# A change to a kernel

A Trainium2 kernel in raw Bass. Each change is traced through the code before it is run; then its result is given, and at the end why.

## The inputs

From the reference program:

~~~python
kernel_name = 'mk_gnn_resnorm_d4_gnn_r8_a47b42'
~~~

The reference program's inputs, by name, type and shape:

~~~text
x: float32 [6250, 96]
src: int32 [106250]
dst: int32 [106250]
edge_attr_17: float32 [106250, 17]
edge_attr_32: float32 [106250, 32]
L0_gnn_W1_msg: float32 [96, 96]
L0_gnn_W1_edge: float32 [32, 96]
L0_gnn_W1_root: float32 [96, 96]
L0_gnn_b1: float32 [96]
L0_gnn_W2_msg: float32 [96, 96]
L0_gnn_W2_edge: float32 [32, 96]
L0_gnn_W2_root: float32 [96, 96]
L0_gnn_b2: float32 [96]
L1_gnn_W1: float32 [96, 17]
L1_gnn_b1: float32 [96]
L1_gnn_W2: float32 [96, 96]
L1_gnn_b2: float32 [96]
L1_gnn_Ws: float32 [96, 96]
L1_gnn_bs: float32 [96]
L1_gnn_Wn: float32 [96, 96]
L1_gnn_bn: float32 [96]
L3_gnn_weight: float32 [96, 96]
L3_gnn_bias: float32 [96]
~~~

## The kernel

This version passes the check below. Parts that the changes do not touch are left out, as marked.

~~~python
from contextlib import ExitStack
import concourse.bass as bass
from concourse import mybir
F32 = mybir.dt.float32
BF16 = mybir.dt.bfloat16
I32 = mybir.dt.int32
I16 = mybir.dt.int16
ALU = mybir.AluOpType
ACT = mybir.ActivationFunctionType
AX = mybir.AxisListType
N, E, D = 6250, 106250, 96
DE32 = 32
COPIES = (0, 64, 96)
PART_AT = (0, 64, 96)
P = 128
QT = 4
Q = QT * P
CT = 4 * QT
CHUNK = CT * P
PAIRS = -(-E // (2 * CHUNK))
EP = PAIRS * 2 * CHUNK
TILES = EP // P
QUARTERS = 8 * PAIRS
STORES = (PAIRS, PAIRS + 3)
GT = 5
GROUPS = 10
GPAIRS = GROUPS // 2
NT = GT * GROUPS
NP = NT * P
GN = GT * P
GF = GT * D
SPLIT_AT = {2: (1, 0, 0), 3: (1, 0, 1), 4: (1, 0, 2), 6: (1, 1, 0), 7: (1, 1, 1), 0: (0, 1, 2)}
# ... lines 33 to 38 left out
SPARSE = 3
# ... lines 40 to 42 left out
WINDOW, WINDOWS = 8, 16
HALF = WINDOW * WINDOWS // 2
HI = 49
# ... lines 46 to 53 left out
BUILT = 25
# ... lines 55 to 66 stand in the diff
    tables = [nc.dram_tensor(f"table{p}", [NP, D], F32).ap() for p in range(PASSES)]
    rows = nc.dram_tensor("scanned_rows", [EP + 1, D], F32).ap()
    keep_sum_d = nc.dram_tensor("keep_sum_d", [1, EP], BF16).ap()
    keep_max_d = nc.dram_tensor("keep_max_d", [1, EP], BF16).ap()
# ... lines 71 to 74 left out
    ordered_ea = {EDGE32: nc.dram_tensor("ordered_ea32_t", [DE32, EP], F32).ap(),
                  EDGE17: nc.dram_tensor("ordered_ea17_t", [DE32, EP], F32).ap()}
    ordered_src = nc.dram_tensor("ordered_src_t", [P, TILES], I32).ap()
    ordered_dst = nc.dram_tensor("ordered_dst", [1 + EP], I32).ap()
# ... lines 79 to 84 stand in the diff
    out_v = out.rearrange("(t p) f -> p t f", p=P)
    bn_dim = nc.vector.BN_STATS_DIM
    ctx = ExitStack()
    with ctx:
        def sb(name, shape, dt=F32, at=None):
            return (at or ctx).enter_context(nc.sbuf_tensor(name, shape, dt))
        def sem(name, at=None):
            return (at or ctx).enter_context(nc.semaphore(name))
        x_sb = sb("x_sb", [P, NT, D])
        r_sb = sb("r_sb", [P, NT, D])
        agg = sb("agg", [P, 2, GT, D])
        node = sb("node", [P, 2, GT, D])
# ... lines 97 to 108 left out
        ids = sb("ids", [P, 2, TILES], I32)
        part = sb("part", [P, TILES], I32)
        lo = {k: sb(f"lo_{k}", [P, TILES], BF16) for k in ("dst", "src")}
        hi = {k: sb(f"hi_{k}", [P, TILES], BF16) for k in ("dst", "src")}
        flag = sb("flag", [P, TILES])
# ... lines 114 to 120 left out
        roots = sb("roots", [P, 3, NT])
        dis, inn, outn = norms[:, 0, :], norms[:, 1, :], norms[:, 2, :]
        dis2 = sb("dis2", [P, NT])
# ... lines 124 to 131 stand in the diff
        start_at = sb("start_at", [P, NT], I32)
        start_ix = sb("start_ix", [GATHERED, SETS], I32)
        key_ix = sb("key_ix", [GATHERED, SETS, KEY_READS], I32)
        zero_row = sb("zero_row", [1, D])
        falls = sb("falls", [P, 1])
        nearest = sb("nearest", [P, 1])
# ... lines 138 to 140 left out
        W = {}
# ... lines 142 to 147 left out
        with ExitStack() as sparse:
            src_ix = sb("src_ix", [P, 2, CT], I32, sparse)
            gath = sb("gath", [P, 2, CT, D], at=sparse)
            hid = sb("hid", [D + 1, 2, Q], at=sparse)
            scan = sb("scan", [D + 1, 2, CHUNK], at=sparse)
            back = sb("back", [P, 2, CT * D], at=sparse)
            hot_lo = sb("hot_lo", [P, 2, 2, QT, P], BF16, sparse)
            hot_hi = sb("hot_hi", [P, 2, 2, QT, NT], BF16, sparse)
            with ExitStack() as of_general:
# ... lines 157 to 167 left out
                one_lo = sb("one_lo", [P, P], at=of_general)
                one_lo_t = sb("one_lo_t", [P, P], at=of_general)
                one_hi = sb("one_hi", [P, NT], at=of_general)
                place = sb("place", [P, NT], at=of_general)
                rank = sb("rank", [P, 1], at=of_general)
                found = sb("found", [P, 1], at=of_general)
                to = sb("to", [P, 1], I32, of_general)
# ... lines 175 to 181 stand in the diff
                with ExitStack() as at_second:
                    key_got = sb("key_got", [GATHERED, SETS, KEY_READS, ROW_EDGES, 2], at=at_second)
                adj = sb("adj", [P, 2, HALF, HI], BF16, of_fast)
# ... lines 185 to 190 stand in the diff
        banks = ctx.enter_context(nc.psum_tensor("banks", [P, 8, 512], F32))
        back_ps = [banks[:, b, 0:QT * D] for b in (0, 1)]
        w_ps = [banks[:, b, 0:QT * D] for b in (2, 3)]
        turn_ps = [banks[0:D, b, :] for b in (4, 5)]
        hid_ps = [banks[0:D, b, :] for b in (6, 7)]
# ... lines 196 to 200 left out
        node_turn_ps = banks[0:D, 2:4, :].rearrange("p b c -> p (b c)")[:, 0:GN]
# ... lines 202 to 204 left out
        before_ps = banks[:, 2, 0:2 * NT]
        lines_ps = banks[:, 2, 0:2 * P]
# ... lines 207 to 213 stand in the diff
        s_near = sem("s_near")
        of_general = ExitStack()
        s_falls = sem("s_falls")
# ... lines 217 to 240 left out
        s_const = sem("s_const")
# ... lines 242 to 248 left out
        s_ea = [sem(f"s_ea{b}") for b in (0, 1)]
        s_keep = [sem(f"s_keep{b}") for b in (0, 1)]
        s_gath = [sem(f"s_gath{k}") for k in range(8)]
        s_hid_ps = sem("s_hid_ps")
        s_hid = sem("s_hid")
# ... lines 254 to 258 left out
        s_w = sem("s_w")
        s_msg = sem("s_msg")
        s_turn = sem("s_turn")
# ... lines 262 to 264 left out
        s_rows = [sem(f"s_rows{b}") for b in (0, 1)]
# ... lines 266 to 271 stand in the diff
        s_roots = sem("s_roots")
        def in_parts(name, *which):
            return {n: sem(f"{name}_{n}", of_general if n > SPARSE else ctx) for n in which}
        s_end_ix = in_parts("s_end_ix", 1, 2, 3, 4, 5, 6)
        s_agg = {n: [sem(f"s_agg{b}_{n}", of_general if n > SPARSE else ctx) for b in (0, 1)] for n in (1, 2, 3, 4, 5, 6)}
# ... lines 277 to 302 left out
        s_window_out = sem("s_window_out")
# ... lines 304 to 333 left out
        def over_groups(eng, *stages):
            def step(i, b, known):
                for stage, lag in stages:
                    g = 2 * i + b - lag if known else None
                    if not known or 0 <= g < GROUPS:
                        stage(i + (b - lag) // 2, (b - lag) % 2, known and g < 2)
            for s in range(4):
                step(s // 2, s % 2, True)
            with eng.Fori(2, GPAIRS) as i:
                step(i, 0, False)
                step(i, 1, False)
            for s in range(GROUPS, GROUPS + max(lag for _, lag in stages)):
                step(s // 2, s % 2, True)
        def edge_columns(i, k):
            c = DE32 * (2 * (i % 2) + k // 4)
            return ea_of[c:c + DE32, k % 4 * Q:k % 4 * Q + Q], lambda n: w_edge_of[c:c + DE32, n, :]
        def pair_loaded(p, i):
            return PAIRS // 2 * p + i // 2 + 1
        def under(i, k, n):
            return type(i) is int and 8 * i + k < n
# ... lines 354 to 380 left out
        def _(sp):
# ... lines 382 to 412 left out
            with sp.If(is_general > 0):
# ... lines 414 to 440 left out
                for p in range(PASSES):
                    keep_d = keep_max_d if IS_MAX[p] else keep_sum_d
                    def loads_of_pair(i, first, last):
                        for b in (0, 1):
# ... lines 445 to 468 left out
                            sp.dma_start(keep[:, b, :], keep_d[0:1, at].to_broadcast([D, CHUNK])).then_inc(s_keep[b], 16)
# ... lines 470 to 473 left out
            with sp.Else():
                for n, w in enumerate((w_l0_edge1, w_l0_edge2, w_edge_in)):
# ... lines 476 to 483 stand in the diff
                            if KIND[p] == EDGE17:
# ... lines 485 to 497 stand in the diff
                        nodes(p)
                def load_adjacency(n, t, j):
                    place, a = HI * n + 3 * t + j, (n + j) % ABUFS
                    if n > 0 or type(t) is not int or t > 0:
                        sp.wait_ge(d_mm, place - 2)
                        sp.sem_inc(s_passed, 1)
                    sp.dma_start(adj_in[:, a, :, :].rearrange("p c h -> p (c h)"),
                                 adjacency[bass.ds(3 * t + j, 1), :, :, :, :].rearrange("o p a c h -> (o p) (a c h)"))\
# ... lines 506 to 512 stand in the diff
                    with sp.Fori(1, TRIOS) as t:
# ... lines 514 to 519 left out
        def _(pool):
            pool.memset(ident[:, :], 1.0)
# ... lines 522 to 528 stand in the diff
            pool.tensor_copy(iota_key[:, :], first_keys())
            pool.tensor_copy(iota_b[:, :], iota_i[:, :]).then_inc(s_const, 1)
            pool.affine_select(out=ident[:, :], in_=ident[:, :], compare_op=ALU.is_equal, fill=0.0, base=0,
                               pattern=[[-1, P]], channel_multiplier=1).then_inc(s_const, 1)
            pool.affine_select(out=upper[:, :], in_=upper[:, :], compare_op=ALU.is_ge, fill=0.0, base=0,
                               pattern=[[1, P]], channel_multiplier=-1).then_inc(s_const, 1)
            pool.wait_ge(s_order, 1)
            def nodes(p):
                n = p + 1
                for b in (0, 1):
                    pool.wait_ge(s_rows[b], 16 * (STORES[b] * (p + 1) + b))
                def gather_ends(i, b, first):
                    if not first:
                        pool.wait_ge({2: s_nturn, 5: s_node}.get(p, s_agg_used)[n], 2 * i + b - 1)
                    pool.wait_ge(s_end_ix[n], 2 * i + b + 1)
                    pool.sem_inc(s_passed, 1)
                    for t in range(GT):
                        pool.indirect_dma_start(
                            agg[:, b, t, :], None, rows[:, :],
                            bass.IndirectOffsetOnAxis(ap=end_ix[:, b, t:t + 1], axis=0),
                        ).then_inc(s_agg[n][b], 16)
                over_groups(pool, (gather_ends, 0))
# ... lines 551 to 580 left out
            with pool.Else():
                pool.wait_ge(s_ids, 32)
                for p in range(SPARSE):
                    for b in (0, 1):
                        pool.wait_ge(s_table[p][b], 16 * GPAIRS)
                    def gather_pair(i, first, last):
                        for b in (0, 1):
                            for k in range(4):
                                if not first and KIND[p] == EDGE17:
                                    pool.wait_ge(s_msg, 8 * i + 4 * b + k - 7)
                                elif not first:
                                    pool.wait_ge(s_turn, QUARTERS * p + 8 * i + 4 * b + k - 7)
                                for t in range(QT * k, QT * k + QT):
                                    n = CT * (2 * i + b) + t
                                    pool.indirect_dma_start(
                                        gath[:, b, t, :], None, tables[p][:, :],
# ... lines 597 to 603 stand in the diff
                        for g in range(SETS):
# ... lines 605 to 610 left out
        def _(pe):
# ... lines 612 to 630 left out
            def settle():
                pe.wait_ge(s_first_weights, 32)
                pe.wait_ge(s_ones_row, 1)
                for g in range(GROUPS):
# ... lines 635 to 641 stand in the diff
                    pe.wait_ge(s_deg, 1)
                    pe.matmul(prefix_ps[:, 0:NT], upper[:, :], deg[:, :], start=True, stop=True)
# ... lines 644 to 658 stand in the diff
                    pe.wait_ge(s_nt[n], 2 * i + b + 1)
# ... lines 660 to 669 left out
                stages = {0: [(turn_nodes, 0), (multiply_r, 1), (multiply_y, 0)],
# ... lines 671 to 677 stand in the diff
                pe.wait_ge(s_y[0], GROUPS)
                with pe.Fori(0, QUARTERS) as q:
# ... lines 680 to 701 left out
                    def hidden(i, k):
                        b, at = k // 4, k % 4 * Q
                        if at == 0:
                            pe.wait_ge(s_part[2], 2 * i + b + 1)
                        if not under(i, k, 2):
                            pe.wait_ge(s_hid, 8 * i + k - 1)
                        for n in range(3):
                            m = pe.matmul(hid_ps[k % 2], w_parts[n][:, :], parts[:, b, at:at + Q],
                                          start=n == 0, stop=n == 2)
                        m.then_inc(s_hid_ps, 1)
# ... lines 712 to 726 left out
                    def turn(i, k):
                        if KIND[p] == PLAIN:
                            pe.wait_ge(s_gath[k], 16 * QT * (PAIRS * p + i + 1))
                        else:
                            pe.wait_ge(s_msg, base + 8 * i + k + 1)
                        if not under(i, k, 2):
                            pe.wait_ge(s_scan, base + 8 * i + k - 1)
                        for t in range(QT):
                            if KIND[p] == PLAIN:
                                rows_in = gath[:, k // 4, QT * (k % 4) + t, :]
                            else:
                                rows_in = msg[:, k % 2, t * D:(t + 1) * D]
                            m = pe.transpose(turn_ps[k % 2][:, t * P:(t + 1) * P], rows_in, ident[:, :])
                        m.then_inc(s_turn, 1)
# ... lines 741 to 784 left out
            with pe.Else():
                settle()
# ... lines 787 to 831 stand in the diff
                        g8 = (k - LAG) % 8
                        b, g = g8 // 4, g8 % 4
                        pe.wait_ge(s_scan, base + 8 * i + k - LAG + 1)
                        if not (first and k < LAG + 2):
                            pe.wait_ge(s_evac, base + 8 * i + k - LAG - 1)
# ... lines 837 to 840 left out
                    def count(i, k, first, last):
# ... lines 842 to 845 left out
                        for s in (0, 1):
                            for t in range(QT):
                                m = pe.matmul(hists_ps[s], hot_lo[:, h, s, t, :], hot_hi[:, h, s, t, :],
                                              start=first and k == 2 and t == 0, stop=last and k == 1 and t == QT - 1,
                                              skip_group_check=True)
                        m.then_inc(s_hist, 1)
                    def count_windows(i, k):
                        if p == 0:
                            return
                        for j in (0, 1):
                            n = WINDOWS * BUILT * (p - 1) + WINDOWS * i + 2 * k + j
                            pe.wait_ge(s_window_hot, n + 1)
                            if not (p == 1 and under(i, k, 1)):
                                pe.wait_ge(s_window_out, n - 1)
                            for a in range(KEY_TILES):
# ... lines 861 to 866 stand in the diff
                            if c >= 1:
# ... lines 868 to 886 left out
                        turn_keys()
# ... lines 888 to 902 stand in the diff
                                count_windows(i + (k - 1) // 8, (k - 1) % 8)
                            turn(i, k)
# ... lines 905 to 958 left out
        def _(act):
            act.dma_start(part[:, :], dst_now).then_inc(s_seq, 16)
# ... lines 961 to 966 stand in the diff
                   .then_inc(s_y[0], 1)
            act.dma_start(ids[:, 0, :], dst_t).then_inc(s_ids, 16)
            act.dma_start(ids[:, 1, :], src_t).then_inc(s_ids, 16)
# ... lines 970 to 1038 left out
            with act.If(is_general > 0):
# ... lines 1040 to 1048 left out
                for p in range(PASSES):
                    base = QUARTERS * p
                    def hidden_relu(i, k):
                        act.wait_ge(s_hid_ps, 8 * i + k + 1)
                        if not under(i, k, 2):
                            act.wait_ge(s_w, base + 8 * i + k - 1)
                        act.activation(hid[0:D, k % 2, :], hid_ps[k % 2], ACT.Relu, bias=W["edge_in_b"][:, 0:1])\
                           .then_inc(s_hid, 1)
# ... lines 1057 to 1106 left out
                    nodes(p)
            with act.Else():
# ... lines 1109 to 1119 stand in the diff
                        g8 = (k - LAG) % 8
# ... lines 1121 to 1124 left out
                        act.wait_ge(s_back, base + 8 * i + k - LAG + 1)
# ... lines 1126 to 1133 left out
                    def take_windows(i, k):
                        half, tile = k // 4, BUILT * (p - 1) + i
                        for j in (0, 1):
                            n = WINDOWS * tile + 2 * k + j
                            if k % 4 == 0 and j == 0 and not (p == 1 and under(i, 0, 1)):
                                act.wait_ge(s_adj[half], 16 * tile)
                            act.wait_ge(s_window_mm, n + 1)
                            at = WINDOW * ((2 * k + j) % (WINDOWS // 2))
                            act.activation(adj[:, half, at:at + WINDOW, :].rearrange("p d h -> p (d h)"), window_ps[j], ACT.Copy)\
                               .then_inc(s_window_out, 1)
                        if k % 4 == 3:
                            act.wait_ge(s_window_out, WINDOWS * tile + 2 * k + 2)
                            act.dma_start(adjacency[bass.ds(tile, 1), :, half, :, :].rearrange("o p c h -> (o p) (c h)"),
                                          adj[:, half, :, :].rearrange("p c h -> p (c h)")).then_inc(s_adj[half], 16)
# ... lines 1148 to 1157 left out
                    if p == 1:
                        for g in range(SETS):
                            act.wait_ge(s_key_turn, g + 1)
# ... lines 1161 to 1173 stand in the diff
                    all_pairs(pair, leave_lines if p == 0 else None)
                    for k in range(LAG):
                        evacuate(PAIRS, k, False)
                    if p == 0:
# ... lines 1178 to 1180 left out
                        act.dma_start(window_at.rearrange("o (t m) -> (o m) t", m=WINDOWS), start_at[0:P:WINDOW, :],
                                      allow_slow_non_contiguous=True)\
# ... lines 1183 to 1189 left out
                    def stage(i, b, w):
                        act.wait_ge(d_var[n], 2 * i + b + 1)
                        act.activation(dev[:, b, 0:w], mean_var[:, b, 0:w, 1], ACT.Sqrt, bias=eps[:, 0:1]).then_inc(d_dev[n], 1)
# ... lines 1193 to 1215 left out
                def leave_turned(i, b, w):
# ... lines 1217 to 1220 left out
                    act.activation(node_t[0:D, b, 0:w * P], dense_turn_ps[:, 0:w * P], ACT.Copy).then_inc(d_nt, 1)
                over_units(act, 4, (deviation(1), 0), (normalise_x, 0))
                over_units(act, 4, (deviation(2), 1), (normalise_y, 1), (leave_turned, 0))
# ... lines 1224 to 1229 stand in the diff
            ve.memset(node_t[D:D + 1, :, :], 1.0).then_inc(s_const, 1)
            ve.wait_ge(s_seq, 32)
# ... lines 1232 to 1244 stand in the diff
            ve.tensor_scalar(general[:, :], falls_ps, 0.5, None, ALU.is_gt).then_inc(s_order, 1)
# ... lines 1246 to 1298 left out
            def nodes(p, dense=False):
# ... lines 1300 to 1370 left out
                def factors(i, b, first):
# ... lines 1372 to 1374 left out
                    ve.scalar_tensor_tensor(shift[:, b, :], mean_var[:, b, :, 0], -1.0, rstd[:, b, :],
                                            ALU.mult, ALU.mult).then_inc(s_rstd[n], 1)
                def parts_zero(i, b, first):
                    ve.wait_ge(s_y[n], 2 * i + b + 1)
                    into_parts(bass.ds((2 * i + b) * GT, GT), GT, 0).then_inc(d_r[0], 1)
# ... lines 1380 to 1386 stand in the diff
                                  4: [(hop, 0), (factors, 0)],
                                  5: [(scale_in, 0), (dense_sum, 1), (factors, 1)]}[p])
            is_general = ve.value_load(general[0:1, 0:1], min_val=0, max_val=1)
            with ve.If(is_general > 0):
# ... lines 1391 to 1398 left out
                ve.tensor_scalar(lower[:, :], upper[:, :], -1.0, 1.0, ALU.mult, ALU.add).then_inc(o_hist_all, 1)
# ... lines 1400 to 1403 left out
                with ve.Fori(0, TILES) as t:
# ... lines 1405 to 1411 stand in the diff
                    ve.tensor_copy(dst_f[:, :], ids[:, 0, bass.ds(t, 1)])
# ... lines 1413 to 1431 left out
                for p in range(PASSES):
                    base = QUARTERS * p
                    keep_op, take_op = (ALU.min, ALU.max) if IS_MAX[p] else (ALU.mult, ALU.add)
                    def message(i, k):
                        ve.wait_ge(s_w, base + 8 * i + k + 1)
                        ve.wait_ge(s_gath[k], 16 * QT * (PAIRS * p + i + 1))
                        if not under(i, k, 2):
                            ve.wait_ge(s_turn, base + 8 * i + k - 1)
                        ve.tensor_tensor(msg[:, k % 2, :], w_ps[k % 2],
                                         gath[:, k // 4, QT * (k % 4):QT * (k % 4) + QT, :].rearrange("p t f -> p (t f)"),
                                         ALU.add if KIND[p] == EDGE32 else ALU.mult).then_inc(s_msg, 1)
# ... lines 1443 to 1518 left out
                    elif p == 3:
                        ve.wait_ge(s_hist, 2 * QUARTERS)
# ... lines 1521 to 1523 left out
                        ve.drain()
# ... lines 1525 to 1544 stand in the diff
                            ve.wait_ge(s_keep[i % 2], 16 * pair_loaded(p, i))
                        if at == 0:
                            if not first:
                                ve.wait_ge(s_back, base + 8 * i + k - 4)
# ... lines 1549 to 1561 left out
                    def window_hots(i, k):
                        for j in (0, 1):
                            n = WINDOWS * BUILT * (p - 1) + WINDOWS * i + 2 * k + j
                            h = 2 * (k % 2) + j
                            if not (p == 1 and under(i, k, 2)):
                                ve.wait_ge(s_window_mm, n - 3)
# ... lines 1568 to 1574 stand in the diff
                        ve.scalar_tensor_tensor(flag[:, :], ids[:, 0, :], float(KEY_HI), hi["src"][:, :], ALU.mult, ALU.add)
                        ve.tensor_copy(part[:, :].bitcast(F32), lo["src"][:, :]).then_inc(s_key, 1)
                    if p == 1:
# ... lines 1578 to 1581 left out
                        for g in range(SETS):
# ... lines 1583 to 1600 stand in the diff
                        ve.tensor_copy(deg[:, :], hists_ps[0]).then_inc(s_deg, 1)
# ... lines 1602 to 1636 left out
                    def stage(i, b, w):
                        ve.wait_ge(d_dev[n], 2 * i + b + 1)
                        ve.reciprocal(rstd[:, b, 0:w], dev[:, b, 0:w])
                        ve.drain()
                        ve.scalar_tensor_tensor(shift[:, b, 0:w], mean_var[:, b, 0:w, 0], -1.0, rstd[:, b, 0:w],
                                                ALU.mult, ALU.mult).then_inc(d_rstd[n], 1)
# ... lines 1643 to 1693 left out
    src, dst = padded(src, EP, NP - 1), padded(dst, EP, NP - 1)
    ea17, ea32 = padded(edge_attr_17, EP), padded(edge_attr_32, EP)
    x = padded(x, NP)
    before = np.concatenate([np.full((1,), -1, dst.dtype), dst[:-1]])
# ... lines 1698 to 1720 left out
~~~

## The check

Each version is built for the chip and then run in the instruction-level simulator with its race detector on. The run must end, and the outputs must be finite and agree with the reference within bounds. A version can fail by a data race, a semaphore race, a deadlock, NaN or inf, wrong values, a read of memory that it has not written, or a refusal by the build. The simulator fills memory that was never written with NaN and refuses most reads of bytes that still belong to an earlier tile. The race detector takes semaphore waits and drains, with what follows from them, as order. Queue order serves between TensorE's matmuls and transposes, except in the row-tile case below; on another engine it does not order a compute instruction's write after an earlier compute instruction's read, whatever the distance. It also counts as data races, when nothing orders them, two engines on one PSUM bank and 32-partition quadrant, reads included; two matmuls from different row tiles of one tiling mode into one bank and quadrant; and two Pool instructions in which different Q7 cores both read or both write the same 16 partitions, the cores being counted from each operand's start partition. A wait on an engine's compute instruction covers its earlier compute instructions. Most reads of SBUF or PSUM bytes last written under another tensor's name are refused, padding included.

## Change 1, to the kernel above

~~~diff
--- before.py
+++ after.py
@@ -55,12 +55,28 @@
 ABUFS = 3
 TRIOS = 16
 UNITS = TRIOS + 1
+PER = 17
+MARGIN = 6
+SPAN = 2 * P
 PASSES = 6
 EDGE32, EDGE17, PLAIN = "edge32", "edge17", "plain"
 KIND = [EDGE32, EDGE32, EDGE17, PLAIN, PLAIN, PLAIN]
 IS_MAX = [True, True, False, False, False, False]
 NORMED = (1, 2, 4, 5)
 HISTOGRAM = {0: "dst", 3: "src"}
+def base_of(tile):
+    return (tile + PER - MARGIN) // PER - 1
+def blocks_of(tile):
+    base, place = base_of(tile), tile % PER
+    both = (base,) if MARGIN <= place < PER - MARGIN else (base, base + 1)
+    return [h for h in both if h >= 0]
+def first_tile(h):
+    return max(0, PER * h - MARGIN)
+def last_tile(h):
+    return min(TILES, PER * (h + 1) + MARGIN) - 1
+ENDING = {q: [h for h in range(NT) if last_tile(h) // QT == q] for q in range(QUARTERS)}
+OVER = [h for h in range(NT) if PER * (h + 1) + MARGIN < TILES]
+UNDER = [h for h in range(NT) if PER * (h + 1) - MARGIN < TILES]
 def gnn_kernel(nc, x_nodes, x_t, src_t, dst_t, dst_now, dst_before, ea17_t, ea32_t, ea17_rows, ea32_rows,
                w_l0_msg1, w_l0_root1, w_l0_edge1, w_l0_msg2, w_l0_root2, w_l0_edge2,
                w_edge_in, b_edge_in, w_edge_out, w_self, w_neigh, w_l3, out):
@@ -79,6 +95,8 @@
     dst_seq = dst_now.rearrange("p n -> (p n)").unsqueeze(0)
     def dst_from(first):
         return bass.AP(dst_now.tensor, dst_now.offset + first, [[NEAR_STEP, P], [1, NEAR]])
+    def dst_past(tile, blocks):
+        return bass.AP(dst_now.tensor, dst_now.offset + P * tile, [[P * PER, len(blocks)], [1, 1]])
     rows_v = rows[0:EP, :].rearrange("(q p j) f -> p q (j f)", p=P, j=QT)
     tables_v = [t.rearrange("(t p) f -> p t f", p=P) for t in tables]
     x_v = x_nodes.rearrange("(t p) f -> p t f", p=P)
@@ -124,8 +142,12 @@
         ident = sb("ident", [P, P])
         upper = sb("upper", [P, P])
         ones = sb("ones", [P, P])
-        iota_i = sb("iota_i", [P, P], I32)
-        iota_b = sb("iota_b", [P, P], BF16)
+        iota_i = sb("iota_i", [P, SPAN], I32)
+        iota_b = sb("iota_b", [P, SPAN], BF16)
+        next_block = sb("next_block", [P, 1], I32)
+        dst_over = sb("dst_over", [P, 1], I32)
+        dst_under = sb("dst_under", [P, 1], I32)
+        strays = sb("strays", [P, 2])
         iota_key = sb("iota_key", [P, KEYS], I16)
         window_key = sb("window_key", [GATHERED, SETS], I32)
         window_key_f = sb("window_key_f", [GATHERED, SETS])
@@ -175,7 +197,6 @@
             with ExitStack() as of_fast:
                 ea_of = sb("ea_of", [P, CHUNK], at=of_fast)
                 w_edge_of = sb("w_edge_of", [P, 3, D], at=of_fast)
-                keep_of = sb("keep_of", [D, 2, 2 * CHUNK], BF16, of_fast)
                 key_t = sb("key_t", [P, 2, KEY_TILES, NT * WINDOWS], at=of_fast)
                 with ExitStack() as at_first:
                     key_lines = sb("key_lines", [P, KEY_BLOCKS, 2, ROW_EDGES, 2], at=at_first)
@@ -185,6 +206,12 @@
                 hot_key = sb("hot_key", [P, 4, KEY_TILES, KEYS], BF16, of_fast)
                 hot_src = sb("hot_src", [P, 4, KEY_TILES, P], BF16, of_fast)
                 msg_now = sb("msg_now", [P, 2, QT * D], at=of_fast)
+                with ExitStack() as of_max:
+                    keep_of = sb("keep_of", [D, 2, 2 * CHUNK], BF16, of_max)
+                with ExitStack() as of_sum:
+                    agg_all = sb("agg_all", [P, NT, D], at=of_sum)
+                hot_dst = back[:, :, :].rearrange("p b x -> p (b x)")[:, 0:2 * QT * SPAN]\
+                    .rearrange("p (h t c) -> p h t c", h=2, t=QT)
         with ExitStack() as dense:
             adj_in = sb("adj_in", [P, ABUFS, P, HI], BF16, dense)
             r_parts = sb("r_parts", [P, 2, NT, 3, D], BF16, dense)
@@ -207,7 +234,8 @@
         key_t_ps = [banks[:, b, 0:2 * KEY_TILES * GATHERED] for b in (6, 7)]
         iota_ps = banks[:, 3, 2 * P:3 * P]
         window_ps = [banks[:, b, 0:KEYS] for b in (2, 3)]
-        hid1_ps, w1_ps = banks[0:D, 6, :], banks[:, 7, 0:QT * D]
+        seg_ps = [banks[:, b, 0:D] for b in (0, 1)]
+        wide_w_ps = [banks[:, b, 0:QT * D] for b in (4, 5)]
         sum_ps = banks[:, 0:6, 0:3 * D].rearrange("p (u j) c -> p u j c", u=2)
         dense_turn_ps = banks[0:D, 6, 0:3 * P]
         dense_y_ps = banks[:, 7, 0:3 * D]
@@ -266,6 +294,8 @@
         s_passed = sem("s_passed")
         s_hot = sem("s_hot")
         s_hist = sem("s_hist")
+        s_seg = sem("s_seg")
+        s_seg_out = sem("s_seg_out")
         s_deg = sem("s_deg")
         s_prefix = sem("s_prefix")
         s_ends = sem("s_ends")
@@ -476,8 +506,6 @@
                     for c in range(4):
                         sp.dma_start(w_edge_of[DE32 * c:DE32 * (c + 1), n, :], w).then_inc(s_w_edge, 16)
                 for p in range(SPARSE):
-                    keep_d = keep_max_d if IS_MAX[p] else keep_sum_d
-                    ea_t = ea17_t if KIND[p] == EDGE17 else ea32_t
                     def loads_of_pair(i, first, last):
                         h, at = i % 2, 2 * CHUNK * i
                         if i > 1:
@@ -485,13 +513,16 @@
                                 sp.wait_ge(s_hid_ps, 8 * (i - 1))
                             else:
                                 sp.wait_ge(s_turn, QUARTERS * p + 8 * (i - 1))
+                        ea_t = ea17_t if KIND[p] == EDGE17 else ea32_t
                         sp.dma_start(ea_of[2 * DE32 * h:2 * DE32 * (h + 1), :],
                                      ea_t[:, at:at + 2 * CHUNK].rearrange("f (b e) -> b f e", b=2)).then_inc(s_ea[h], 16)
+                        if KIND[p] == EDGE17:
+                            return
                         if i > 1:
                             sp.wait_ge(s_scan, QUARTERS * p + 8 * (i - 1))
                         if p == 0 and first:
                             sp.wait_ge(s_keep_out, 32)
-                        sp.dma_start(keep_of[:, h, :], keep_d[0:1, at:at + 2 * CHUNK].to_broadcast([D, 2 * CHUNK]))\
+                        sp.dma_start(keep_of[:, h, :], keep_max_d[0:1, at:at + 2 * CHUNK].to_broadcast([D, 2 * CHUNK]))\
                           .then_inc(s_keep[h], 16)
                     all_pairs(loads_of_pair)
                     if p < 2:
@@ -506,7 +537,7 @@
                       .then_inc(d_adj[a], 16)
                 for half in (0, 1):
                     sp.wait_ge(s_adj[half], 16 * 2 * BUILT)
-                sp.wait_ge(s_agg[SPARSE][0], 16 * GT)
+                sp.wait_ge(s_seg, QUARTERS)
                 for n in range(SPARSE):
                     for j in range(3):
                         load_adjacency(n, 0, j)
@@ -522,7 +553,8 @@
             pool.memset(upper[:, :], 1.0)
             pool.memset(ones[:, :], 1.0)
             pool.memset(zero_row[:, :], 0.0)
-            pool.iota(iota_i[:, :], [[1, P]], base=0, channel_multiplier=0).then_inc(s_const, 1)
+            pool.iota(next_block[:, :], [[0, 1]], base=P, channel_multiplier=P)
+            pool.iota(iota_i[:, :], [[1, SPAN]], base=0, channel_multiplier=0).then_inc(s_const, 1)
             pool.iota(first_keys(), [[KEY_HI, WINDOW], [1, HI]], base=0, channel_multiplier=0)
             pool.iota(window_key[:, :], [[GATHERED, SETS]], base=0, channel_multiplier=1)
             pool.drain()
@@ -597,7 +629,8 @@
                                         bass.IndirectOffsetOnAxis(ap=ids[:, 1, n:n + 1], axis=0),
                                     ).then_inc(s_gath[4 * b + k], 16)
                     all_pairs(gather_pair)
-                    nodes(p)
+                    if p < 2:
+                        nodes(p)
                     if p == 0:
                         pool.wait_ge(s_key_rows, 16)
                         pool.wait_ge(s_key_ix, 1)
@@ -635,7 +668,7 @@
                     if g >= 2:
                         pe.wait_ge(s_copied[0], g - 1)
                     products(s_mm[0], r_ps[g % 2], x_columns(g, k=D + 1), "root1")
-            def nodes(p, prefix_ps):
+            def nodes(p, prefix_ps, fast=False):
                 n = p + 1
                 if p == 0:
                     pe.wait_ge(s_weights, 16 * (len(loads) - 3))
@@ -644,15 +677,15 @@
                     pe.matmul(prefix_ps[:, NT:2 * NT], ones[:, :], deg[:, :], start=True, stop=True).then_inc(s_prefix, 1)
                     pe.wait_ge(s_ends, 1)
                 def turn_nodes(i, b, first):
-                    if p == 2:
+                    if p == 2 and not fast:
                         pe.wait_ge(s_agg[n][b], 16 * GT * (i + 1))
-                    else:
+                    elif p != 2:
                         pe.wait_ge(s_node[n], 2 * i + b + 1)
                     if not (first and b == 0):
                         pe.wait_ge(s_nt[n], 2 * i + b)
                     for t in range(GT):
-                        m = pe.transpose(node_turn_ps[:, t * P:(t + 1) * P],
-                                         agg[:, b, t, :] if p == 2 else node[:, b, t, :], ident[:, :])
+                        of_node = node[:, b, t, :] if p != 2 else agg_all[:, (2 * i + b) * GT + t, :] if fast else agg[:, b, t, :]
+                        m = pe.transpose(node_turn_ps[:, t * P:(t + 1) * P], of_node, ident[:, :])
                     m.then_inc(s_nturn[n], 1)
                 def multiply_y(i, b, first):
                     w = {0: "msg2", 2: "neigh", 5: "l3"}[p]
@@ -671,7 +704,12 @@
                           1: [(multiply_r, 2), (turn_nodes, 0)],
                           2: [(turn_nodes, 0), (multiply_y, 0)],
                           5: [(turn_nodes, 0), (multiply_y, 0)]}.get(p)
-                if stages:
+                if fast and p == 2:
+                    pe.wait_ge(s_seg_out, NT)
+                    for g in range(GROUPS):
+                        for stage, _ in stages:
+                            stage(g // 2, g % 2, g < 2)
+                elif stages:
                     over_groups(pe, *stages)
             is_general = pe.value_load(general[0:1, 0:1], min_val=0, max_val=1)
             with pe.If(is_general > 0):
@@ -787,45 +825,19 @@
                 for p in range(SPARSE):
                     base = QUARTERS * p
                     pe.wait_ge(s_copied[p], GROUPS)
-                    def hidden(i, k):
-                        columns, weights = edge_columns(i, k)
+                    def turn(i, k):
+                        b = k // 4
                         if k == 0:
                             pe.wait_ge(s_ea[i % 2], 16 * pair_loaded(p, i))
-                        if not under(i, k, 1):
-                            pe.wait_ge(s_hid, 8 * i + k)
-                        pe.matmul(hid1_ps, weights(2), columns, start=True, stop=True)\
-                          .then_inc(s_hid_ps, 1)
-                    def edge_rows(i, k):
-                        pe.wait_ge(s_hid, 8 * i + k + 1)
-                        if not under(i, k, 1):
-                            pe.wait_ge(s_msg, 8 * i + k)
-                        for t in range(QT):
-                            m = pe.matmul(w1_ps[:, t * D:(t + 1) * D], hid[:, k % 2, t * P:(t + 1) * P], W["edge_out"][:, :],
-                                          start=True, stop=True)
-                        m.then_inc(s_w, 1)
-                    def turn(i, k):
-                        b = k // 4
-                        if KIND[p] == EDGE32 and k == 0:
-                            pe.wait_ge(s_ea[i % 2], 16 * pair_loaded(p, i))
-                        if KIND[p] == EDGE17:
-                            pe.wait_ge(s_msg, 8 * i + k + 1)
-                        else:
-                            pe.wait_ge(s_gath[k], 16 * QT * (PAIRS * p + i + 1))
+                        pe.wait_ge(s_gath[k], 16 * QT * (PAIRS * p + i + 1))
                         if not under(i, k, 2):
                             pe.wait_ge(s_scan, base + 8 * i + k - 1)
                         for t in range(QT):
-                            if KIND[p] == EDGE17:
-                                rows_in = msg_now[:, k % 2, t * D:(t + 1) * D]
-                            else:
-                                rows_in = gath[:, b, QT * (k % 4) + t, :]
-                            m = pe.matmul(turn_ps[k % 2][:, t * P:(t + 1) * P], rows_in,
-                                          ident[:, :], start=t == 0, stop=KIND[p] == EDGE17 and t == QT - 1,
-                                          is_transpose=True, skip_group_check=True)
-                        if KIND[p] == EDGE32:
-                            columns, weights = edge_columns(i, k)
-                            m = pe.matmul(turn_ps[k % 2], weights(p), columns, start=False, stop=True,
-                                          skip_group_check=True)
-                        m.then_inc(s_turn, 1)
+                            pe.matmul(turn_ps[k % 2][:, t * P:(t + 1) * P], gath[:, b, QT * (k % 4) + t, :],
+                                      ident[:, :], start=t == 0, stop=False, is_transpose=True, skip_group_check=True)
+                        columns, weights = edge_columns(i, k)
+                        pe.matmul(turn_ps[k % 2], weights(p), columns, start=False, stop=True,
+                                  skip_group_check=True).then_inc(s_turn, 1)
                     def turn_back(i, k, first):
                         if first and k < LAG:
                             return
@@ -861,6 +873,47 @@
                                 m = pe.matmul(window_ps[j], hot_src[:, 2 * (k % 2) + j, a, :], hot_key[:, 2 * (k % 2) + j, a, :],
                                               start=a == 0, stop=a == KEY_TILES - 1)
                             m.then_inc(s_window_mm, 1)
+                    def sum_by_node():
+                        def hidden(q):
+                            i, k = q // 8, q % 8
+                            columns, weights = edge_columns(i, k)
+                            if k == 0:
+                                pe.wait_ge(s_ea[i % 2], 16 * pair_loaded(p, i))
+                            if q >= 2:
+                                pe.wait_ge(s_hid, q - 1)
+                            pe.matmul(hid_ps[q % 2], weights(2), columns, start=True, stop=True).then_inc(s_hid_ps, 1)
+                        def edge_rows(q):
+                            pe.wait_ge(s_hid, q + 1)
+                            if q >= 2:
+                                pe.wait_ge(s_msg, q - 1)
+                            for t in range(QT):
+                                m = pe.matmul(wide_w_ps[q % 2][:, t * D:(t + 1) * D], hid[:, q % 2, t * P:(t + 1) * P],
+                                              W["edge_out"][:, :], start=True, stop=True)
+                            m.then_inc(s_w, 1)
+                        def sum_quarter(q):
+                            pe.wait_ge(s_msg, q + 1)
+                            for t in range(QT):
+                                tile = QT * q + t
+                                for h in blocks_of(tile):
+                                    if tile == first_tile(h) and h >= 2:
+                                        pe.wait_ge(s_seg_out, h - 1)
+                                    c = P * (h - base_of(tile))
+                                    m = pe.matmul(seg_ps[h % 2], hot_dst[:, q % 2, t, c:c + P], msg_now[:, q % 2, t * D:(t + 1) * D],
+                                                  start=tile == first_tile(h), stop=tile == last_tile(h), skip_group_check=True)
+                            m.then_inc(s_seg, 1)
+                        for q in range(3):
+                            hidden(q)
+                        for q in range(2):
+                            edge_rows(q)
+                        for q in range(QUARTERS):
+                            if q + 3 < QUARTERS:
+                                hidden(q + 3)
+                            if 1 <= q <= 8 * BUILT:
+                                count_windows((q - 1) // 8, (q - 1) % 8)
+                            if q + 2 < QUARTERS:
+                                edge_rows(q + 2)
+                            sum_quarter(q)
+                        pe.wait_ge(s_window_out, WINDOWS * BUILT * p)
                     def turn_lines():
                         pe.wait_ge(s_key, 1)
                         for c in range(KEY_BLOCKS):
@@ -888,15 +941,11 @@
                     if p == 0:
                         pe.wait_ge(s_w_edge, 16 * 12)
                     if KIND[p] == EDGE17:
-                        hidden(0, 0)
-                        hidden(0, 1)
-                        edge_rows(0, 0)
+                        sum_by_node()
+                        nodes(p, before_ps, fast=True)
+                        continue
                     def pair(i, first, last):
                         for k in range(8):
-                            if KIND[p] == EDGE17 and not (last and k > 5):
-                                hidden(i + (k + 2) // 8, (k + 2) % 8)
-                            if KIND[p] == EDGE17 and not (last and k == 7):
-                                edge_rows(i + (k + 1) // 8, (k + 1) % 8)
                             turn_back(i, k, first)
                             count(i, k, first, False)
                             if not (first and k == 0) and not (last and k > 0):
@@ -961,6 +1010,10 @@
             act.dma_start(flag[:, :].bitcast(I32), dst_before).then_inc(s_seq, 16)
             act.dma_start(near(0), dst_from(0)).then_inc(s_near, 16)
             act.dma_start(near(1), dst_from(CROWD)).then_inc(s_near, 16)
+            act.dma_start(dst_over[0:len(OVER), :], dst_past(PER + MARGIN, OVER), allow_slow_non_contiguous=True)\
+               .then_inc(s_near, 16)
+            act.dma_start(dst_under[0:len(UNDER), :], dst_past(PER - MARGIN, UNDER), allow_slow_non_contiguous=True)\
+               .then_inc(s_near, 16)
             for g in range(GROUPS):
                 act.wait_ge(s_mm[0], g + 1)
                 act.activation(of_group(x_sb, 0, g), y_ps[g % 2].rearrange("p (t f) -> p t f", f=D), ACT.Copy)\
@@ -1109,11 +1162,6 @@
                 settle()
                 for p in range(SPARSE):
                     base = QUARTERS * p
-                    def hidden_relu(i, k):
-                        act.wait_ge(s_hid_ps, 8 * i + k + 1)
-                        if not under(i, k, 2):
-                            act.wait_ge(s_w, 8 * i + k - 1)
-                        act.activation(hid[0:D, k % 2, :], hid1_ps, ACT.Relu, bias=W["edge_in_b"][:, 0:1]).then_inc(s_hid, 1)
                     def evacuate(i, k, first):
                         if first and k < LAG:
                             return
@@ -1161,13 +1209,33 @@
                             act.activation(key_t[:, :, :, g * GATHERED:(g + 1) * GATHERED],
                                            key_t_ps[g % 2].rearrange("p (k a w) -> p k a w", k=2, a=KEY_TILES), ACT.Copy)\
                                .then_inc(s_key_t, 1)
+                    def sum_by_node():
+                        def hidden_relu(q):
+                            act.wait_ge(s_hid_ps, q + 1)
+                            if q >= 2:
+                                act.wait_ge(s_w, q - 1)
+                            act.activation(hid[0:D, q % 2, :], hid_ps[q % 2], ACT.Relu, bias=W["edge_in_b"][:, 0:1])\
+                               .then_inc(s_hid, 1)
+                        def leave_sums(q):
+                            for h in ENDING[q]:
+                                act.wait_ge(s_seg, q + 1)
+                                act.activation(agg_all[:, h, :], seg_ps[h % 2], ACT.Copy).then_inc(s_seg_out, 1)
+                        for q in range(3):
+                            hidden_relu(q)
+                        for q in range(QUARTERS):
+                            if q + 3 < QUARTERS:
+                                hidden_relu(q + 3)
+                            if q > 0:
+                                leave_sums(q - 1)
+                            if 1 <= q <= 8 * BUILT:
+                                take_windows((q - 1) // 8, (q - 1) % 8)
+                        leave_sums(QUARTERS - 1)
                     if KIND[p] == EDGE17:
-                        hidden_relu(0, 0)
-                        hidden_relu(0, 1)
+                        sum_by_node()
+                        nodes(p)
+                        continue
                     def pair(i, first, last):
                         for k in range(8):
-                            if KIND[p] == EDGE17 and not (last and k > 5):
-                                hidden_relu(i + (k + 2) // 8, (k + 2) % 8)
                             evacuate(i, k, first)
                             if p > 0 and not (first and k == 0) and not (last and k > 0):
                                 take_windows(i + (k - 1) // 8, (k - 1) % 8)
@@ -1224,6 +1292,7 @@
         @block.vector
         def _(ve):
             ve.memset(eps[:, :], EPS)
+            ve.memset(strays[:, :], 0.0)
             ve.memset(ends[:, NT:], 0)
             ve.memset(w_in[DE32:COPIES[1], :], 0.0)
             ve.memset(hid[D:D + 1, :, :], 1.0)
@@ -1232,13 +1301,19 @@
             ve.tensor_tensor(keep_s[:, :], part[:, :], flag[:, :].bitcast(I32), ALU.is_lt)
             ve.drain()
             ve.tensor_reduce(falls[:, :], keep_s[:, :], AX.X, ALU.max)
-            ve.wait_ge(s_near, 32)
+            ve.wait_ge(s_near, 64)
+            ve.wait_ge(s_const, 1)
+            ve.tensor_tensor(strays[0:len(OVER), 0:1], next_block[0:len(OVER), :], dst_over[0:len(OVER), :], ALU.is_gt)
+            ve.tensor_tensor(strays[0:len(UNDER), 1:2], dst_under[0:len(UNDER), :], next_block[0:len(UNDER), :], ALU.is_ge)
             ve.tensor_tensor(near(0), near(0), near(1), ALU.bitwise_xor)
             ve.drain()
             ve.tensor_reduce(nearest[:, :], near(0), AX.X, ALU.min)
             ve.drain()
-            ve.scalar_tensor_tensor(falls[:, :], nearest[:, :], float(WINDOW), falls[:, :], ALU.is_lt, ALU.max)\
-              .then_inc(s_falls, 1)
+            ve.scalar_tensor_tensor(falls[:, :], nearest[:, :], float(WINDOW), falls[:, :], ALU.is_lt, ALU.max)
+            ve.drain()
+            ve.tensor_tensor(falls[:, :], falls[:, :], strays[:, 0:1], ALU.max)
+            ve.drain()
+            ve.tensor_tensor(falls[:, :], falls[:, :], strays[:, 1:2], ALU.max).then_inc(s_falls, 1)
             ve.memset(scan[D:D + 1, :, :], 1.0)
             ve.memset(back[D:D + 1, :, :], 1.0).then_inc(s_ones_row, 1)
             ve.wait_ge(s_falls_sum, 1)
@@ -1380,7 +1455,7 @@
                 if p == 2 and dense:
                     for half in (0, 1):
                         ve.wait_ge(s_adj[half], 16 * 2 * BUILT)
-                over_groups(ve, (end_ix_ahead, 0), *{0: [(add_and_rectify, 0)],
+                over_groups(ve, *[(end_ix_ahead, 0)] * (not (dense and p == 2)), *{0: [(add_and_rectify, 0)],
                                   1: [(add_and_rectify, 0), (factors, 0)],
                                   2: [(dense_sum, 0), (factors, 0)] + [(parts_zero, 1)] * dense,
                                   3: [(hop, 0)],
@@ -1405,7 +1480,7 @@
                     ve.wait_ge(o_load, 48 * t + 48)
                     for n, at in ((0, DST_AT), (1, SRC_AT)):
                         ve.tensor_copy(edge_row[:, at:at + 1].bitcast(I32), ids[:, n, bass.ds(t, 1)])
-                    ve.tensor_scalar(one_lo[:, :], iota_b[:, :], lo["dst"][:, bass.ds(t, 1)], None, ALU.is_equal)
+                    ve.tensor_scalar(one_lo[:, :], iota_b[:, 0:P], lo["dst"][:, bass.ds(t, 1)], None, ALU.is_equal)
                     ve.tensor_scalar(one_hi[:, :], iota_b[:, 0:NT], hi["dst"][:, bass.ds(t, 1)], None, ALU.is_equal)\
                       .then_inc(o_one, 1)
                     ve.tensor_copy(dst_all_f[:, :], dst_all[:, :])
@@ -1525,20 +1600,12 @@
                     nodes(p)
             with ve.Else():
                 settle()
-                ve.tensor_copy(iota_ps, iota_b[:, :])
+                ve.tensor_copy(iota_ps, iota_b[:, 0:P])
                 ve.drain()
                 ve.memset(key_lines[TILES % P:P, KEY_BLOCKS - 1, :, :, :], -1.0)
                 for p in range(SPARSE):
                     base = QUARTERS * p
                     keep_op, take_op = (ALU.min, ALU.max) if IS_MAX[p] else (ALU.mult, ALU.add)
-                    def message(i, k):
-                        ve.wait_ge(s_w, 8 * i + k + 1)
-                        ve.wait_ge(s_gath[k], 16 * QT * (PAIRS * p + i + 1))
-                        if not under(i, k, 2):
-                            ve.wait_ge(s_turn, base + 8 * i + k - 1)
-                        ve.tensor_tensor(msg_now[:, k % 2, :], w1_ps,
-                                         gath[:, k // 4, QT * (k % 4):QT * (k % 4) + QT, :].rearrange("p t f -> p (t f)"),
-                                         ALU.mult).then_inc(s_msg, 1)
                     def scan_quarter(i, k, first):
                         b, at = k // 4, k % 4 * Q
                         if k == 0:
@@ -1568,7 +1635,7 @@
                             for a in range(KEY_TILES):
                                 ve.tensor_scalar(hot_key[:, h, a, :], iota_key[:, :], key_t[:, 0, a, bass.ds(n, 1)],
                                                  None, ALU.is_equal)
-                                last = ve.tensor_scalar(hot_src[:, h, a, :], iota_b[:, :], key_t[:, 1, a, bass.ds(n, 1)],
+                                last = ve.tensor_scalar(hot_src[:, h, a, :], iota_b[:, 0:P], key_t[:, 1, a, bass.ds(n, 1)],
                                                         None, ALU.is_equal)
                             last.then_inc(s_window_hot, 1)
                     def make_keys():
@@ -1583,18 +1650,43 @@
                             last = ve.tensor_scalar(key_got[:, g, :, :, 0], key_got[:, g, :, :, 0],
                                                     window_key_f[:, g:g + 1], None, ALU.subtract)
                         last.then_inc(s_key_rel, 1)
+                        for a in range(NT):
+                            tiles = slice(max(0, PER * a - (PER - MARGIN)), min(TILES, PER * a + MARGIN))
+                            ve.tensor_scalar(flag[:, tiles], ids[:, 0, tiles], float(-P * (a - 1)), None, ALU.add)
                         ve.wait_ge(s_key_t, SETS)
+                    def sum_by_node():
+                        def hots_of_dst(q):
+                            if q >= 2:
+                                ve.wait_ge(s_seg, q - 1)
+                            ve.tensor_tensor(hot_dst[:, q % 2, :, :],
+                                             flag[:, QT * q:QT * (q + 1)].unsqueeze(2).to_broadcast([P, QT, SPAN]),
+                                             iota_b[:, :].unsqueeze(1).to_broadcast([P, QT, SPAN]), ALU.is_equal)
+                        def message(q):
+                            i, k = q // 8, q % 8
+                            ve.wait_ge(s_w, q + 1)
+                            ve.wait_ge(s_gath[k], 16 * QT * (PAIRS * p + i + 1))
+                            ve.tensor_tensor(msg_now[:, q % 2, :], wide_w_ps[q % 2],
+                                             gath[:, k // 4, QT * (k % 4):QT * (k % 4) + QT, :].rearrange("p t f -> p (t f)"),
+                                             ALU.mult).then_inc(s_msg, 1)
+                        hots_of_dst(0)
+                        message(0)
+                        for q in range(QUARTERS):
+                            if q + 1 < QUARTERS:
+                                hots_of_dst(q + 1)
+                                message(q + 1)
+                            if q < 8 * BUILT:
+                                window_hots(q // 8, q % 8)
+                    if KIND[p] == EDGE17:
+                        sum_by_node()
+                        nodes(p, dense=True)
+                        continue
                     def pair(i, first, last):
                         for k in range(8):
                             if p > 0 and not last:
                                 window_hots(i, k)
-                            if KIND[p] == EDGE17 and not (last and k == 7):
-                                message(i + (k + 1) // 8, (k + 1) % 8)
                             scan_quarter(i, k, first)
                             if p == 0:
                                 one_hots(i, k, first)
-                    if KIND[p] == EDGE17:
-                        message(0, 0)
                     all_pairs(pair, make_keys if p == 0 else None)
                     if p == 0:
                         ve.wait_ge(s_hist, QUARTERS)
~~~

### Trace

1. The diff, in order.
- Constants: PER=17, MARGIN=6, SPAN=256, and `base_of`, `blocks_of`, `first_tile`, `last_tile`, ENDING, OVER, UNDER.
- `dst_past`: a strided view of `dst_now`.
- Buffers: `iota_i` and `iota_b` widen to 256; `next_block`, `dst_over`, `dst_under` and `strays` are new. `keep_of` moves into `of_max`, `agg_all` takes that place in `of_sum`, and `hot_dst` is a view of `back`.
- PSUM: `seg_ps` in banks 0, 1; `wide_w_ps` in 4, 5.
- Semaphores: `s_seg`, `s_seg_out`.
- SP: no keep load in pass 2; the adjacency load waits on `s_seg`.
- Pool: an iota for `next_block`; no `nodes(2)` on the fast path.
- PE, ACT, DVE: `sum_by_node` replaces the pass 2 scan.
- ACT start: two more loads on `s_near`.
- DVE start: a `strays` memset, a wait on `s_const`, two comparisons, two maxima.
- DVE: the `if p == 1:` block rebases `flag`, and `end_ix_ahead` is dropped for dense pass 2.

2. Sizes. CHUNK = 2048, PAIRS = ceil(106250/4096) = 26, EP = 106496, TILES = 832, QUARTERS = 208, NT = 50.
Tile 0: base 11//17-1 = -1, blocks [0], c = 128. Tile 11: base 0, blocks 0 and 1; `first_tile(1)` = 11. Tile 22: base 0, blocks 0 and 1; `last_tile(0)` = 22. Tile 23: base 1, block 1 only. Tile 827: base 48, blocks 48 and 49; `first_tile(49)` = 827. Tile 831: the same blocks, and both end there. Every block gets one start and one stop.

3. Does `flag` hold dst minus 128*base? The slice for a is [17a-11, 17a+6), which is exactly base a-1, and a=49 reaches 831. A padded edge has dst 6399; 6399 - 6144 = 255, in the upper half, block 49. Values 0..255 are exact in BF16. Closed by `float(-P * (a - 1))`.
Is the old `flag` still being read? The rewrite follows use of `key_got`, whose gather Pool issues after `pool.wait_ge(s_key_rows, 16)`, so the printed order puts the key lines before it. The copy and turn lines between are partly left out.

4. Seg banks. Block h shares a bank with h-2. `last_tile(h-2)` = 17h-12 and `first_tile(h)` = 17h-6, six tiles apart, so in a later quarter. For h=2: last tile 22 is in quarter 5, first tile 28 in quarter 7, and PE waits `s_seg_out` >= 1. ACT gives it in iteration 6, after `s_seg` >= 6. For h=49: PE waits 48; block 47 ends at tile 821, quarter 205, and tile 827 is in quarter 206. No PE write meets the ACT read in that bank. Closed by `pe.wait_ge(s_seg_out, h - 1)`.

5. Can the three queues lock?
- PE hidden(2) waits `s_hid` 1, which relu(0) gives.
- ACT relu(2) waits `s_w` 1, from edge_rows(0), queued after hidden(2).
- PE at q=0: hidden(3) waits `s_hid` 2; edge_rows(2) waits `s_hid` 3 and `s_msg` 1; DVE message(0) needs `s_w` 1.
- q=1: count_windows(0,0) needs window_hots(0,0), which DVE issues after message(1), needing `s_w` 2. Already given.
- DVE hots_of_dst(2) waits `s_seg` 1, from PE q=0.
- Middle, q=100: ACT relu(103) needs `s_w` 102, and edge_rows(101) ran at PE q=99.
- Last: q=207 issues no hidden or edge_rows, and ACT's final `leave_sums(207)` waits `s_seg` 208.

No cycle.

6. `hot_dst` is F32, 2*4*256 = 2048 elements, inside the 3072 of `back`, and keeps that tensor's name. Are pass 1 stores from `back` finished? Pool's nodes(1) waits `s_rows` for both buffers before gathering, and DVE's nodes(1) consumes those gathers before pass 2. The matmul operands `hot_dst` and `msg_now` are both F32. Slot reuse waits `s_seg` >= q-1, so quarter q-2 has been read. `msg_now[q%2]` is overwritten only after hots_of_dst(q) has made the same wait. Closed.

7. `agg_all` takes 50*96*4 = 19200 bytes against 16384 for `keep_of`, growth 2816, plus 768 for the iotas and a few small columns. The total cannot be formed. PE reads `agg_all` after `pe.wait_ge(s_seg_out, NT)`, and all 50 blocks are evacuated by then. Whether the dense tensors overlay `agg_all` depends on sizes left out.

8. The new start-up test. DMA counts: four loads into `s_near` make 64, and DVE waits for 64, the full sum. OVER is h=0..47, highest tile 822; UNDER is h=0..48, highest tile 827. Both are inside `dst_now`. The `strays` memset is separated from its rewrite by drains, and each `falls` update has a drain before it.

9. Who writes `next_block`? Pool: `pool.iota(next_block[:, :], [[0, 1]], base=P, channel_multiplier=P)`, followed by the iota of `iota_i` with `.then_inc(s_const, 1)`. DVE then does `ve.wait_ge(s_const, 1)` and reads `next_block[0:len(OVER), :]`.
Is Pool's iota the only increment that can raise `s_const` to 1? No. DVE itself, a few lines earlier, issues `ve.memset(node_t[D:D + 1, :, :], 1.0).then_inc(s_const, 1)`. If that memset finishes first, the value is 1 with Pool still in its memsets, and the wait passes.

10. Does anything else order DVE after Pool there? Between the memset and the read stand `ve.wait_ge(s_seq, 32)` and `ve.wait_ge(s_near, 64)`, both raised by DMAs that ACT issues at the head of its queue, with no printed wait on Pool. The drains concern only DVE. The Trainium skill's overview says the engines run in parallel and synchronise only through semaphores. So the threshold of 1 cannot tell DVE's increment from Pool's. Pool and DVE increments of this semaphore are unordered, and the wait asks for one of them rather than the full sum.
In time the long DMAs probably let Pool finish, so values would likely be right; the order is still unproved.

11. Class of that fault. The wait at 1 can be met by either of two increments on different engines, which is the definition of a semaphore race. The wait stands before the unordered read of `next_block`, so the semaphore finding is met ahead of the data race that follows from it.

12. Other places. The SP adjacency load waits `s_seg` 208, which covers the reads of `gath`, `hid` and `back`. Banks 2, 3 pass from the windows to `node_turn_ps` after `pe.wait_ge(s_window_out, WINDOWS * BUILT * p)`, 16*25*2 = 800, the last window copied. Closed.

13. Weighing. The new fast sum holds in indices, banks and queue order. The fault is in start-up, on every schedule: `ve.wait_ge(s_const, 1)` is satisfiable by DVE's own earlier memset as well as by Pool's iota. The forecast is a semaphore race, with a data race on `next_block` as the second reading of the same fault.

Verdict before the run: it fails with a semaphore race (chance of passing: 8 in 100).

### Result

The version failed with a data race.

~~~text
RaceCondition: Single-core race (core 0)
READ(next_block) without proper synchronization with prior op WRITE(next_block) which is Pool instruction #10, but this READ is only synchronized with Pool instructions through #4.
Prior Instruction I-1471 :  PL Iota out=[dt.int32@next_block_set:[[1, 128], [1, 1]]] pattern=[[0, 1]] base=128 channel_multiplier=128 
Current Instruction I-39203 : DVE TensorTensor wait:S[s_const]>=1 out=[dt.float32@strays_set:[[2, 48], [1, 1]]] in=[dt.int32@next_block_set:[[1, 48], [1, 1]], dt.int32@dst_over_set:[[1, 48], [1, 1]]] op=AluOpType.is_gt 
~~~

## Trying a fix

Steps 9 and 10 found this. DVE's TensorTensor I-39203, waiting for s_const>=1, reads next_block, written by Pool's Iota #10 (I-1471); its order reaches only Pool's #4. Pool's four printed increments plus DVE's one make 5, so the wait must ask for 5.

~~~diff
--- before.py
+++ after.py
@@ -1303,5 +1303,5 @@
             ve.tensor_reduce(falls[:, :], keep_s[:, :], AX.X, ALU.max)
             ve.wait_ge(s_near, 64)
-            ve.wait_ge(s_const, 1)
+            ve.wait_ge(s_const, 5)
             ve.tensor_tensor(strays[0:len(OVER), 0:1], next_block[0:len(OVER), :], dst_over[0:len(OVER), :], ALU.is_gt)
             ve.tensor_tensor(strays[0:len(UNDER), 1:2], dst_under[0:len(UNDER), :], next_block[0:len(UNDER), :], ALU.is_ge)
~~~

A count of 5 needs both engines' printed increments, the iota of iota_i after next_block included. Pool makes all four before its wait on s_order, so no cycle arises, and no semaphore or space is added. The remaining risks are an increment of s_const in a left-out line and a second fault further on, such as dense tensors over agg_all, which the early stop hid. The trace found the new sum otherwise sound. Chance of passing: 72 in 100.

The patched version passed the check.

The run confirms that a count of 5 orders the read and exposed no second fault; the patched version was not run on a chip. "must ask for 5" is false: by the code 2 would do, since a drain puts DVE's increment before the wait. At 5, DVE also waits for `iota_b`, `ident` and `upper`, which this read does not need. That no left-out line raises `s_const` is likely, not shown.

## Why change 1 failed

The deciding rule comes from code and message together: a count that the waiter's own engine can supply orders no other engine. Before the change neither `next_block` nor this wait stood in these lines, so nothing needed protecting.

The hazard is real on a chip, since the Trainium skill's overview says engines synchronise only through semaphores. A stale read would spoil `strays`, which can steer the choice of path; wrong output is possible rather than certain.

The trace in hindsight. Steps 9 and 10 found the right line and both increments. Step 11 went wrong on the class of the finding: it put the semaphore finding "ahead of the data race that follows from it", and the run reported the data race.

Its semaphore reading passed over the drain that puts DVE's increment before the wait, so that this increment alone already meets it. And step 11's "definition of a semaphore race" is too wide, since two engines raising one semaphore is no fault in itself: in the patched version both still raise `s_const`, and a wait for 5 counts all five printed increments. Step 10 had already shown a read of another engine's write without an order, which the check's text makes a data race.

The tile, quarter and semaphore numbers of steps 2, 4, 5 and 8 recount correctly. The trace named no second, separate fault, and the passing run showed none.

To carry over. When a change adds a wait on a semaphore that several engines raise, list every increment that can have reached it, the waiting engine's own included. If those that a drain or an earlier wait already puts before this wait, as a drain puts DVE's here, meet the threshold without the producer, and nothing else orders the read after the write, the new read is a data race on the buffer.
